# Padding the dispatch rows of both expert FFNs to a 576-byte pitch, and moving three set-up tensors to the early SBUF region

A Trainium2 kernel in raw Bass, reviewed for correctness before it was run.

## The reference

~~~python
import numpy as np
import jax
import jax.numpy as jnp
def _softmax(x, axis=-1):
    return jax.nn.softmax(x, axis=axis)
def _gelu(x):
    return jax.nn.gelu(x, approximate=True)
def _silu(x):
    return jax.nn.silu(x)
def _sigmoid(x):
    return jax.nn.sigmoid(x)
def _layernorm(x, axis=-1, eps=1e-05):
    m = jnp.mean(x, axis=axis, keepdims=True)
    v = jnp.var(x, axis=axis, keepdims=True)
    return (x - m) / jnp.sqrt(v + eps)
def _scatter_add(tgt, idx, src, axis=0):
    return tgt.at[idx].add(src)
def _segment_sum(src, seg, n):
    return jax.ops.segment_sum(src, seg, n)
kernel_name = 'mk_adaln_ffn_d2_seqx_r8_23f270'
def setup_inputs(seed: int=0):
    np.random.seed(seed)
    _w = jnp.asarray
    def _rec_inputs():
        import jax
        import jax.numpy as jnp
        _rk = jax.random.key(seed)
        x = -0.0002919 + 1 * jax.random.normal(jax.random.fold_in(_rk, 1), (2, 512, 128), jnp.float32)
        _lenS = 512 - jax.random.randint(jax.random.fold_in(_rk, 7), (2,), 0, max(1, 512 // 4) + 1, jnp.int32)
        _lenS2 = 512 - jax.random.randint(jax.random.fold_in(_rk, 8), (2,), 0, max(1, 512 // 4) + 1, jnp.int32)
        cond_1024 = 0.0061147 + 1.02565 * jax.random.normal(jax.random.fold_in(_rk, 11), (2, 128), jnp.float32)
        _validS = jnp.arange(512)[None, :] < _lenS[:, None]
        _validS2 = jnp.arange(512)[None, :] < _lenS2[:, None]
        _causal = jnp.tril(jnp.ones((512, 512), dtype=bool))
        mask_Bx1x1xS_ff0 = jnp.where(jnp.ones((2, 1, 1, 512), dtype=bool), 0.0, -1000000000.0).astype(jnp.float32)
        return (x, cond_1024, mask_Bx1x1xS_ff0)
    x, cond_1024, mask_Bx1x1xS_ff0 = _rec_inputs()
    def _L0_cond_setup():
        import jax, jax.numpy as jnp
        import numpy as np
        EMBED = 128
        HEADS = 16
        HDIM = EMBED // HEADS
        MASK_OUT = -10000.0
        def _split_heads(t):
            B, T, _ = t.shape
            return t.reshape(B, T, HEADS, HDIM).transpose(0, 2, 1, 3)
        key = jax.random.key(seed)
        ks = jax.random.split(key, 12)
        B, S = (4, 1023)
        scale = 0.02
        return {'word_hidden_states': jax.random.normal(ks[0], (B, S, EMBED), jnp.float32), 'image_hidden_states': jax.random.normal(ks[1], (B, EMBED), jnp.float32), 'attention_mask': jnp.zeros((B, 1, 1, S), jnp.float32), 'c_attn_w': jax.random.normal(ks[2], (EMBED, 3 * EMBED), jnp.float32) * scale, 'c_attn_b': jnp.zeros((3 * EMBED,), jnp.float32), 'c_proj_w': jax.random.normal(ks[3], (EMBED, EMBED), jnp.float32) * scale, 'c_proj_b': jnp.zeros((EMBED,), jnp.float32), 'uk_w': jax.random.normal(ks[4], (EMBED, EMBED), jnp.float32) * scale, 'uk_b': jnp.zeros((EMBED,), jnp.float32), 'uv_w': jax.random.normal(ks[5], (EMBED, EMBED), jnp.float32) * scale, 'uv_b': jnp.zeros((EMBED,), jnp.float32)}
    _L0_cond_all = _L0_cond_setup()
    _L0_cond_in = {k: v for k, v in _L0_cond_all.items() if k in ('c_attn_w', 'c_attn_b', 'c_proj_w', 'c_proj_b', 'uk_w', 'uk_b', 'uv_w', 'uv_b')}
    del _L0_cond_all
    def _L0_ffn_setup():
        import jax, jax.numpy as jnp
        import numpy as np
        D_MODEL = 128
        D_HIDDEN = 512
        NUM_EXPERT = 8
        TOP_K = 2
        B, N = (1, 1024)
        def _expert_mlp(x, W1, b1, W2, b2, W3, b3):
            h = jax.nn.gelu(jnp.einsum('bnd,dh->bnh', x, W1) + b1, approximate=False)
            h = jax.nn.gelu(jnp.einsum('bnh,hk->bnk', h, W2) + b2, approximate=False)
            return jnp.einsum('bnh,hd->bnd', h, W3) + b3
        key = jax.random.key(seed)
        ks = jax.random.split(key, 8)
        s1 = 1.0 / np.sqrt(D_MODEL)
        s2 = 1.0 / np.sqrt(D_HIDDEN)
        return {'x': jax.random.normal(ks[0], (B, N, D_MODEL), jnp.float32), 'expert_tokens': jax.random.normal(ks[1], (NUM_EXPERT, D_MODEL), jnp.float32), 'W1': jax.random.normal(ks[2], (NUM_EXPERT, D_MODEL, D_HIDDEN), jnp.float32) * s1, 'b1': jnp.zeros((NUM_EXPERT, D_HIDDEN), jnp.float32), 'W2': jax.random.normal(ks[3], (NUM_EXPERT, D_HIDDEN, D_HIDDEN), jnp.float32) * s2, 'b2': jnp.zeros((NUM_EXPERT, D_HIDDEN), jnp.float32), 'W3': jax.random.normal(ks[4], (NUM_EXPERT, D_HIDDEN, D_MODEL), jnp.float32) * s2, 'b3': jnp.zeros((NUM_EXPERT, D_MODEL), jnp.float32)}
    _L0_ffn_all = _L0_ffn_setup()
    _L0_ffn_in = {k: v for k, v in _L0_ffn_all.items() if k in ('expert_tokens', 'W1', 'b1', 'W2', 'b2', 'W3', 'b3')}
    del _L0_ffn_all
    def _L1_cond_setup():
        import jax, jax.numpy as jnp
        import numpy as np
        import math
        IN_F = 128
        OUT_F = 128
        B = 16
        L = 512
        key = jax.random.key(seed)
        k1, k2, k3 = jax.random.split(key, 3)
        Efou = jax.random.normal(k1, (B, L, IN_F), dtype=jnp.float32)
        y = jax.random.normal(k2, (B, IN_F), dtype=jnp.float32)
        weight = jax.random.normal(k3, (1, OUT_F, IN_F, 1), dtype=jnp.float32)
        return {'Efou': Efou, 'y': y, 'weight': weight}
    _L1_cond_all = _L1_cond_setup()
    _L1_cond_in = {k: v for k, v in _L1_cond_all.items() if k in ('weight',)}
    del _L1_cond_all
    def _L1_ffn_setup():
        import jax, jax.numpy as jnp
        import numpy as np
        N_EXP = 8
        TOP_K = 2
        CAPACITY_FACTOR = 1.25
        key = jax.random.key(seed)
        ks = jax.random.split(key, 5)
        B, T, D = (4, 128, 128)
        H = 4 * D
        E = N_EXP
        x = jax.random.normal(ks[0], (B, T, D), jnp.float32)
        gate_w = jax.random.normal(ks[1], (D, E), jnp.float32) * 0.02
        c_fc = jax.random.normal(ks[2], (E, D, H), jnp.float32) * 0.02
        fc_bias = jnp.zeros((E, 1, H), jnp.float32)
        c_proj = jax.random.normal(ks[3], (E, H, D), jnp.float32) * 0.02
        proj_bias = jnp.zeros((E, 1, D), jnp.float32)
        return dict(x=x, gate_w=gate_w, c_fc=c_fc, fc_bias=fc_bias, c_proj=c_proj, proj_bias=proj_bias)
    _L1_ffn_all = _L1_ffn_setup()
    _L1_ffn_in = {k: v for k, v in _L1_ffn_all.items() if k in ('gate_w', 'c_fc', 'fc_bias', 'c_proj', 'proj_bias')}
    del _L1_ffn_all
    return {'x': x, 'cond_1024': cond_1024, 'mask_Bx1x1xS_ff0': mask_Bx1x1xS_ff0, 'L0_cond_c_attn_w': _L0_cond_in['c_attn_w'], 'L0_cond_c_attn_b': _L0_cond_in['c_attn_b'], 'L0_cond_c_proj_w': _L0_cond_in['c_proj_w'], 'L0_cond_c_proj_b': _L0_cond_in['c_proj_b'], 'L0_cond_uk_w': _L0_cond_in['uk_w'], 'L0_cond_uk_b': _L0_cond_in['uk_b'], 'L0_cond_uv_w': _L0_cond_in['uv_w'], 'L0_cond_uv_b': _L0_cond_in['uv_b'], 'L0_ffn_expert_tokens': _L0_ffn_in['expert_tokens'], 'L0_ffn_W1': _L0_ffn_in['W1'], 'L0_ffn_b1': _L0_ffn_in['b1'], 'L0_ffn_W2': _L0_ffn_in['W2'], 'L0_ffn_b2': _L0_ffn_in['b2'], 'L0_ffn_W3': _L0_ffn_in['W3'], 'L0_ffn_b3': _L0_ffn_in['b3'], 'L1_cond_weight': _L1_cond_in['weight'], 'L1_ffn_gate_w': _L1_ffn_in['gate_w'], 'L1_ffn_c_fc': _L1_ffn_in['c_fc'], 'L1_ffn_fc_bias': _L1_ffn_in['fc_bias'], 'L1_ffn_c_proj': _L1_ffn_in['c_proj'], 'L1_ffn_proj_bias': _L1_ffn_in['proj_bias']}
def reference(x, cond_1024, mask_Bx1x1xS_ff0, L0_cond_c_attn_w, L0_cond_c_attn_b, L0_cond_c_proj_w, L0_cond_c_proj_b, L0_cond_uk_w, L0_cond_uk_b, L0_cond_uv_w, L0_cond_uv_b, L0_ffn_expert_tokens, L0_ffn_W1, L0_ffn_b1, L0_ffn_W2, L0_ffn_b2, L0_ffn_W3, L0_ffn_b3, L1_cond_weight, L1_ffn_gate_w, L1_ffn_c_fc, L1_ffn_fc_bias, L1_ffn_c_proj, L1_ffn_proj_bias):
    import jax
    import jax.numpy as jnp
    def _L0_cond_ref(word_hidden_states, image_hidden_states, attention_mask, c_attn_w, c_attn_b, c_proj_w, c_proj_b, uk_w, uk_b, uv_w, uv_b):
        import jax, jax.numpy as jnp
        import numpy as np
        EMBED = 128
        HEADS = 16
        HDIM = EMBED // HEADS
        MASK_OUT = -10000.0
        def _split_heads(t):
            B, T, _ = t.shape
            return t.reshape(B, T, HEADS, HDIM).transpose(0, 2, 1, 3)
        B, S, _ = word_hidden_states.shape
        qkv = word_hidden_states @ c_attn_w + c_attn_b
        q_word, k_word, v_word = jnp.split(qkv, 3, axis=-1)
        img = image_hidden_states[:, None, :]
        k_img = img @ uk_w.T + uk_b
        v_img = img @ uv_w.T + uv_b
        k = jnp.concatenate([k_img, k_word], axis=1)
        v = jnp.concatenate([v_img, v_word], axis=1)
        q = _split_heads(q_word)
        k = _split_heads(k)
        v = _split_heads(v)
        scores = jnp.einsum('bhqd,bhkd->bhqk', q, k) / jnp.sqrt(jnp.float32(HDIM))
        qi = jnp.arange(S)[:, None]
        kj = jnp.arange(S + 1)[None, :]
        causal = kj <= qi + 1
        scores = jnp.where(causal[None, None], scores, jnp.float32(MASK_OUT))
        zero_col = jnp.zeros(attention_mask.shape[:-1] + (1,), attention_mask.dtype)
        mask = jnp.concatenate([zero_col, attention_mask], axis=-1)
        scores = scores + mask
        attn = jax.nn.softmax(scores, axis=-1)
        out = jnp.einsum('bhqk,bhkd->bhqd', attn, v)
        out = out.transpose(0, 2, 1, 3).reshape(B, S, EMBED)
        out = out @ c_proj_w + c_proj_b
        return out
    def _L0_ffn_ref(x, expert_tokens, W1, b1, W2, b2, W3, b3):
        import jax, jax.numpy as jnp
        import numpy as np
        D_MODEL = 128
        D_HIDDEN = 512
        NUM_EXPERT = 8
        TOP_K = 2
        B, N = (1, 1024)
        def _expert_mlp(x, W1, b1, W2, b2, W3, b3):
            h = jax.nn.gelu(jnp.einsum('bnd,dh->bnh', x, W1) + b1, approximate=False)
            h = jax.nn.gelu(jnp.einsum('bnh,hk->bnk', h, W2) + b2, approximate=False)
            return jnp.einsum('bnh,hd->bnd', h, W3) + b3
        scores = jnp.einsum('bnd,ed->bne', x, expert_tokens)
        _, topk_idx = jax.lax.top_k(scores, TOP_K)
        outputs = jnp.zeros_like(x)
        num_expert = W1.shape[0]
        for i in range(num_expert):
            w = jnp.mean((topk_idx == i).astype(x.dtype), axis=-1, keepdims=True)
            y = _expert_mlp(x, W1[i], b1[i], W2[i], b2[i], W3[i], b3[i])
            outputs = outputs + y * w
        return outputs
    def _L1_cond_ref(Efou, y, weight):
        import jax, jax.numpy as jnp
        import numpy as np
        import math
        IN_F = 128
        OUT_F = 128
        B = 16
        L = 512
        b, img_size, in_f = Efou.shape
        out_f = weight.shape[1]
        scale = 1.0 / math.sqrt(in_f)
        w = scale * weight[:, :, :, 0] * y[:, None, :]
        dnorm = jax.lax.rsqrt(jnp.sum(w * w, axis=2, keepdims=True) + 1e-08)
        w = w * dnorm
        E = Efou.reshape(b, in_f, img_size)
        x = jnp.einsum('boi,bil->bol', w, E)
        return x.reshape(b, img_size, out_f)
    def _L1_ffn_ref(x, gate_w, c_fc, fc_bias, c_proj, proj_bias):
        import jax, jax.numpy as jnp
        import numpy as np
        N_EXP = 8
        TOP_K = 2
        CAPACITY_FACTOR = 1.25
        B, T, D = x.shape
        n = B * T
        E, k = (N_EXP, TOP_K)
        cap = int(CAPACITY_FACTOR * n * k / E)
        xt = x.reshape(n, D)
        logits = xt @ gate_w
        top_logits, top_idx = jax.lax.top_k(logits, k)
        masked = jnp.full_like(logits, -jnp.inf)
        masked = masked.at[jnp.arange(n)[:, None], top_idx].set(top_logits)
        router_probs = jax.nn.softmax(masked, axis=-1)
        exp_mask = jax.nn.one_hot(top_idx, E, dtype=jnp.int32)
        exp_mask = jnp.transpose(exp_mask, (1, 0, 2))
        exp_rank = jnp.cumsum(exp_mask.reshape(k * n, E), axis=0) - 1
        exp_rank = exp_rank.reshape(k, n, E)
        exp_mask = exp_mask * (exp_rank < cap).astype(jnp.int32)
        used_capacity = jnp.sum(exp_mask, axis=(0, 1))
        exp_rank = jnp.sum(exp_mask * exp_rank, axis=-1)
        exp_weights = exp_mask.astype(x.dtype) * router_probs[None]
        rank_oh = jax.nn.one_hot(exp_rank, cap, dtype=x.dtype)
        cb_weight = jnp.einsum('kne,knc->nec', exp_weights, rank_oh)
        sec_mask = (cb_weight != 0).astype(x.dtype)
        exp_batches = jnp.einsum('nec,nd->ecd', sec_mask, xt)
        h = jnp.einsum('ecd,edh->ech', exp_batches, c_fc) + fc_bias
        h = jax.nn.gelu(h, approximate=False)
        exp_out = jnp.einsum('ech,ehd->ecd', h, c_proj) + proj_bias
        out = jnp.einsum('nec,ecd->nd', cb_weight, exp_out)
        return out.reshape(B, T, D)
    x = x + _L0_ffn_ref(_L0_cond_ref(x, cond_1024, mask_Bx1x1xS_ff0, L0_cond_c_attn_w, L0_cond_c_attn_b, L0_cond_c_proj_w, L0_cond_c_proj_b, L0_cond_uk_w, L0_cond_uk_b, L0_cond_uv_w, L0_cond_uv_b), L0_ffn_expert_tokens, L0_ffn_W1, L0_ffn_b1, L0_ffn_W2, L0_ffn_b2, L0_ffn_W3, L0_ffn_b3)
    x = x + _L1_ffn_ref(_L1_cond_ref(x, cond_1024, L1_cond_weight), L1_ffn_gate_w, L1_ffn_c_fc, L1_ffn_fc_bias, L1_ffn_c_proj, L1_ffn_proj_bias)
    return x
_drawn_inputs = setup_inputs
def setup_inputs(seed=0):
    import zlib
    import numpy as np
    out = dict(_drawn_inputs(seed))
    spreads = {'L0_cond_c_attn_b': (0.0, 0.615),
     'L0_cond_c_proj_b': (0.0, 0.1),
     'L0_cond_uk_b': (0.0, 0.8),
     'L0_cond_uv_b': (0.0, 0.8),
     'L0_ffn_b1': (0.0, 0.358),
     'L0_ffn_b2': (0.0, 0.1),
     'L0_ffn_b3': (0.0, 0.1),
     'L1_ffn_fc_bias': (0.0, 0.47),
     'L1_ffn_proj_bias': (0.0, 0.1)}
    factors = {'L0_cond_c_attn_w': 2.936, 'L0_cond_uk_w': 8.0, 'L0_cond_uv_w': 5.741, 'L0_ffn_W1': 2.865}
    for name, (base, spread) in spreads.items():
        noise = np.random.default_rng([zlib.crc32(name.encode()), seed]).standard_normal(out[name].shape)
        drawn = base * np.exp(spread * noise) if base else spread * noise
        out[name] = jnp.asarray(drawn.astype(out[name].dtype))
    for name, factor in factors.items():
        out[name] = (out[name] * factor).astype(out[name].dtype)
    return out
~~~

## The kernel before

This version passed the check below.

Parts that the change does not touch are left out, as marked.

~~~python
from contextlib import ExitStack
import concourse.bass as bass
from concourse import mybir
ALU = mybir.AluOpType
ACT = mybir.ActivationFunctionType
F32 = mybir.dt.float32
BF16 = mybir.dt.bfloat16
F16 = mybir.dt.float16
I32 = mybir.dt.int32
U32 = mybir.dt.uint32
AX_X = mybir.AxisListType.X
P = 128
B, S, D = 2, 512, 128
R = S // P
H, HD = 16, 8
G = 4
NG = H // G
KC = S // P
E = 8
HID = 512
HC = HID // P
SM_SCALE = float(HD) ** -0.5
MASKED = -30000.0
Q_PART = (0, 0, 0, 1, 1, 2)
K_PART = (0, 1, 2, 0, 1, 0)
ROWS = len(Q_PART) * HD
MASK_ROW = 64
MAX_ROW = 96
SLOTS = 4
ONES2 = 1.0 + 16256 / 2 ** 23
IMG = 32
LEAD = 7
GATHERED = 3
SLOTS0 = B * S
NB = (2 * B * S + E * (P - 1) + LEAD) // P
CAP = int(1.25 * B * S * 2 / E)
CT = -(-CAP // P)
LAST = CAP - (CT - 1) * P
CLEAR_RUN = 4
N_CLEAR0 = 4
N_CLEAR = 2
IN_UP = 16.0
W_UP = 128.0
DOWN = 1.0 / (IN_UP * W_UP)
PRODUCTS = ((0, 0), (0, 1), (1, 0))
W_TILES = HC * HC + 2 * HC
PAIRS = E // 2
W3_FIRST = HC + (PAIRS - 1) * HC
LAST_PAIR = W3_FIRST + HC
W_RING = 4
DUMP1 = E * CAP
EARLY = 2
PREPARED = 5
ROW_B1, ROW_B2, ROW_FC, ROW_QK, ROW_UK, ROW_PROJ, ROW_UV, ROW_ET, ROW_IMG = (
    0, E * HC, 2 * E * HC, 3 * E * HC, 3 * E * HC + 2, 3 * E * HC + 3, 3 * E * HC + 4,
    3 * E * HC + 5, 3 * E * HC + 5 + E)
N_ROWS = ROW_IMG + B
def score_units():
    out = []
    for kc in range(KC):
        heads = 1 if kc < 2 else kc if kc == 2 else 4
        out += [(kc, heads, j) for j in range(0, G, heads)]
    return out
UNITS = score_units()
NU = len(UNITS)
P_RING = 8
O_RING = 6
LAG = 2
def build(nc, x, cond, mask, attn_w, attn_b, proj_w, proj_b, uk_w, uk_b, uv_w, uv_b,
          et, W1, b1, W2, b2, W3, b3, l1w, gate_w, c_fc, fc_b, c_proj, pr_b, out):
    ctx = ExitStack()
    with ctx:
        def dram(name, shape, dt):
            return nc.dram_tensor(name, shape, dt).ap()
        def sem(name):
            return ctx.enter_context(nc.semaphore(name))
        q_rows_d = [dram(f"q_rows{b}", (ROWS, H, S), BF16) for b in range(B)]
        k_rows_d = [dram(f"k_rows{b}", (ROWS, H, IMG + S), BF16) for b in range(B)]
        FREE1 = 1 + 2 * B * S
        x0_d = dram("x0_slots", (E * SLOTS0, 2 * D + 2), F16)
        x1_d = dram("x1_slots", (DUMP1 + 2 * B * S, D + 1), F32)
        y0_d = dram("y0_rows", (FREE1, D), F32)
        y1_d = dram("y1_rows", (FREE1 + E * CT * P, D), F32)
        def sb(name, shape, dt=F32, stack=ctx):
            return stack.enter_context(nc.sbuf_tensor(name, shape, dt))
        with ExitStack() as pre:
            early = sb("early", [P, 4, H, 32], F32, pre)
            hsel, place, onec, vplace = (early[:, n] for n in range(4))
            k32 = sb("k32", [P, B, IMG + S], F32, pre)
            xT = sb("xT", [P, B, S], F32, pre)
            q32 = sb("q32", [P, B, S], F32, pre)
            part = sb("part", [P, 2 * B, 3, IMG + S], BF16, pre)
            wqkv = sb("wqkv", [P, 3 * D], F32, pre)
            wqk = sb("wqk", [P, 2, D], F32, pre)
            rows_own = sb("rows_own", [P, D], F32, pre)
            mask_sb = sb("mask_sb", [B, S], F32, pre)
            mres = sb("mres", [B, S], F32, pre)
            vb_bc = sb("vb_bc", [P, D], F32, pre)
            cond_bc = sb("cond_bc", [P, B, D], F32, pre)
            res = sb("res", [P, 2, IMG + S], F32, pre)
            lw_sb, sq_sb, uk_sb, uv_sb, ukT, uvT = (
                sb(n, [P, P], F32, pre)[:, :] for n in ("lw", "sq", "uk", "uv", "ukT", "uvT"))
        w2_sb = [[sb(f"w2_sb{k}{q}", [P, E * HID], F16) for q in range(2)] for k in range(HC)]
        zeros = w2_sb[HC - 1][1][:, 2 * 2 * HID:]
        w1_all = [sb(f"w1_sb{q}", [P, E * HID], F16) for q in range(2)]
        w1_sb = [[w1_all[q][:, m * E * P:(m + 1) * E * P] for q in range(2)] for m in range(HC)]
        w_ring = [sb(f"w_ring{n}", [P, E * P]) for n in range(W_RING)]
        x_sb = sb("x_sb", [P, B, R, D])
        sent = sb("sent", [P, B, 2, R, D + 1])
        ident = sb("ident", [P, P])
        identh = sb("identh", [P, P], F16)
        identb = sb("identb", [P, P], BF16)
        tri = sb("tri", [P, P], BF16)
        onesb = sb("onesb", [P, P], BF16)
        cols = sb("cols", [P, N_ROWS])
        gate_sb = sb("gate_sb", [P, E])
        wc_sb = sb("wc_sb", [P, B, P])
        wcT_sb = sb("wcT_sb", [P, B, P])
        iota_e = sb("iota_e", [P, R, E])
        base0 = sb("base0", [P, E])
        tcut = sb("tcut", [1, E, SLOTS0 // P])
        bidx = sb("bidx", [1, NB, E])
        warm = sb("warm", [P, 2])
        dump = sb("dump", [P, 2 * B * R])
        rank_d = sb("rank_d", [P, 2, B, R])
        lg = sb("lg", [P, B, R, E])
        free_row = sb("free_row", [P, E, CT])
        is_free = sb("is_free", [P, CT])
        top_v = sb("top_v", [P, B, R, 8])
        top_i = sb("top_i", [P, B, R, 8], U32)
        top_f = sb("top_f", [P, B, R, 8])
        oh = sb("oh", [P, 2, B, R, E])
        ohsum = sb("ohsum", [P, B, R, E])
        cnt = sb("cnt", [P, 2, B, E])
        cntb = sb("cntb", [P, 2, B, E], BF16)
        rank = sb("rank", [P, 2, B, R, E])
# ... lines 137 to 141 left out
        slot1 = sb("slot1", [P, 2, B, R], I32)
        p_sb = sb("p_sb", [P, 2, B, R])
        dl = sb("dl", [P, B, R])
        th = sb("th", [P, B, R])
        sel = sb("sel", [P, B, R, E])
        slot_no = sb("slot_no", [P, CAP], F16)
        nbge = sb("nbge", [1, E, SLOTS0 // P])
        nblk = sb("nblk", [1, E])
        cumb = sb("cumb", [1, E])
        ended = sb("ended", [1, NB, E])
        endblk = sb("endblk", [1, NB, E])
        tabf = sb("tabf", [1, 5, NB])
        tab = sb("tab", [1, 2, NB], I32)
        with ExitStack() as at:
            p_ring = sb("p_ring", [P, P_RING, S], F32, at)
            o_sb = sb("o_sb", [P, O_RING, S], F32, at)
            onT = sb("onT", [P, R, P], F32, at)
            aT = sb("aT", [P, R, P], F32, at)
            pimg = sb("pimg", [P, 2, S], F32, at)
            mpart = sb("mpart", [B, 3, S], BF16, at)
            zero_row = sb("zero_row", [3, S], BF16, at)
            fill = sb("fill", [P, 3], F32, at)
            mrow = sb("mrow", [3 * G, 2, S], BF16, at)
            on_sb = sb("on_sb", [P, 2, H, HD], F32, at)
            mA = sb("mA", [P, B, KC, H], F32, at)
            qr = sb("qr", [P, SLOTS, G, S], BF16, at)
            kr = sb("kr", [P, SLOTS, G, IMG + S], BF16, at)
            rows_sb = sb("rows_sb", [P, D], F32, at)
            proj_sb = sb("proj_sb", [P, D], F32, at)
            nrm = sb("nrm", [P, B, 8], F32, at)
            causal_a = sb("causal_a", [P, P], BF16, at)
            hmask = sb("hmask", [P, H], F32, at)
            head_of = sb("head_of", [P, H], F32, at)
            v_sb = sb("v_sb", [P, B, KC, H, HD + 1], F32, at)
            vimg = sb("vimg", [P, B], F32, at)
            kimg_bd = sb("kimg_bd", [P, B, H], F32, at)
            vimg_bd = sb("vimg_bd", [P, B, H, 32], F32, at)
            simg = sb("simg", [P, B, KC, H], F32, at)
            negm = sb("negm", [P, KC, G], F32, at)
            mr = sb("mr", [P, KC, G], F32, at)
            mp = sb("mp", [P, KC, 3, G], BF16, at)
            rden = sb("rden", [P, H], F32, at)
        w3_sb = [[sb(f"w3_sb{k}{q}", [P, E * P], F16) for q in range(2)] for k in range(HC)]
        b3_sb = sb("b3_sb", [P, E * D])
        fc_sb = sb("fc_sb", [P, E, HID])
        cp_sb = sb("cp_sb", [P, E, HC, D])
        prb_sb = sb("prb_sb", [P, E, D])
        back = sb("back", [P, 2, B, R, D])
        early0 = back[:, :, :, :, :].rearrange("p k b r d -> p (k b r d)").bitcast(F16)
        onehot0 = early0[:, 0:GATHERED * B * R * P].rearrange("p (i q n) -> p i q n", i=GATHERED, q=B * R)
        xg_lead = early0[:, GATHERED * B * R * P:GATHERED * (B * R * P + 2 * D + 2)].rearrange(
            "p (i n) -> p i n", i=GATHERED)
        id_all = sb("id_all", [P, NB], I32)
        id_now = sb("id_now", [P, 2], I32)
        id1 = sb("id1", [P, E, CT], I32)
        xcT = sb("xcT", [P, B, R, P])
        with ExitStack() as f0:
            xg = sb("xg", [P, 2, 2 * D + 2], F16, f0)
            xgT = sb("xgT", [P, 2, 2, P], F16, f0)
            h32 = sb("h32", [P, 2, HID], F32, f0)
            z32 = sb("z32", [P, HID], F32, f0)
            h1 = sb("h1", [P, 2, 2, HID], F16, f0)
            h2 = sb("h2", [P, 2, 2, HID], F16, f0)
            y_sb = sb("y_sb", [P, 2, D], F32, f0)
        tg = sb("tg", [P, 2, CT, D + 1])
        tgT = sb("tgT", [P, 2, 2, CAP], F16)
        hT = sb("hT", [P, 2, 2, HC, CAP], F16)
        z_sb = [sb(f"z_sb{n}", [P, CT, D]) for n in range(2)]
        z_sb += [w1_sb[n][1].bitcast(F32)[:, 0:CT * D].rearrange("p (c d) -> p c d", c=CT) for n in range(2)]
        fc16, cp16 = ([t[:, :].rearrange("p (e n) -> p e n", e=E) for t in w2_sb[k]] for k in range(2))
        onehot = [t[:, 0:B * R * CAP].rearrange("p (q n) -> p q n", q=B * R)
                  for t in (w2_sb[2][1], w2_sb[3][1])]
        xc16 = [w2_sb[3][0][:, q * B * R * D:(q + 1) * B * R * D].rearrange("p (b n) -> p b n", b=B)
                for q in range(2)]
        tg_early = [w1_sb[e][0].bitcast(F32)[:, 0:CT * (D + 1)].rearrange("p (c d) -> p c d", c=CT)
                    for e in range(EARLY)]
        h1_32 = w2_sb[2][0][:, :].bitcast(F32)[:, 0:HC * CAP].rearrange("p (c n) -> p c n", c=HC)
        def sems(names):
            return [sem(n) for n in names.split()]
# ... lines 221 to 245 left out
        xg_in = [sem(f"xg_in{n}") for n in range(2)]
        lead_in, marked, id_copied = sems("lead_in marked id_copied")
        y_out = [sem(f"y_out{n}") for n in range(2)]
        back_in = [sem(f"back_in{n}") for n in range(B)]
# ... lines 250 to 298 left out
        for n in range(groups + LAG):
            first = a_pieces(n) if n < groups + 1 else []
            if n == groups:
                first = first + tail(0)
            schedule += merged(first, by_group[n - LAG] if n >= LAG else [])
        schedule += tail(1) + [("total",)]
        a_order = [p for p in schedule if p[0] not in ("s", "pv")]
        a_at = {p: i for i, p in enumerate(a_order)}
        pair = [ctx.enter_context(nc.psum_tensor(f"pair{n}", [P, 2, 512], F32)) for n in range(2)]
        single = [ctx.enter_context(nc.psum_tensor(f"bank{n}", [P, 512], F32)) for n in range(4, 8)]
        def bank(n):
            return pair[n // 2][:, n % 2, :] if n < 4 else single[n - 4][:, :]
        FC_BANKS = (2, 3, 6, 7)
        XC_BANKS = ((0, 1), (4, 5))
# ... lines 313 to 320 left out
        def chunk_of(w):
            n, k = divmod(w, NU)
            return n * KC + UNITS[k][0]
        def table(eng, row, first, n):
            _, values = nc.values_load_multi_w_load_instructions(
                tab[0:1, row, bass.ds(first, n)], engines=[eng], min_val=0,
                max_val=(E - 1) if row == 0 else E * SLOTS0 - P,
                skip_runtime_bounds_check_because="the table's values are clamped when it is made")
            return values
# ... lines 330 to 346 left out
        def _(sp):
            sp.dma_start(x_sb[:, :, :, :], x.rearrange("b (p r) d -> p b r d", r=R)).then_inc(x_in, 16)
            for at_row, n, src in (
# ... lines 350 to 357 left out
                    (ROW_IMG, B, cond)):
                sp.dma_start(rows_sb[at_row:at_row + n, :], src).then_inc(rows_in, 16)
            for to, source, signal in (
                    (vb_bc[:, :], attn_b[2 * D:3 * D].partition_broadcast(P), cond_in),
                    (mask_sb[:, :], mask.rearrange("b i j s -> (b i j) s"), mask_in),
# ... lines 363 to 366 left out
                    (gate_sb[:, :], gate_w, misc_in)):
                sp.dma_start(to, source).then_inc(signal, 16)
            def store_parts(b):
                for i in range(2):
                    n = 2 * b + i
                    rows = (k_rows_d if i else q_rows_d)[b].rearrange("(c d) h t -> (d h) c t", d=HD)
                    width = IMG + S if i else S
                    def store(first, last, m, copies):
                        src = part[:, n, m:m + last - first, 0:width] if copies == 1 else (
                            part[:, n, m:m + 1, 0:width].broadcast_to([P, copies, width]))
                        sp.dma_start(rows[:, first:last], src).then_inc(rows_out[n], 16)
                    sp.wait_ge(hi_ready, n + 1)
                    store(*((5, 6, 0, 1) if i else (0, 3, 0, 3)))
# ... lines 380 to 382 left out
                    store(*((0, 3, 0, 1) if i else (5, 6, 2, 1)))
            def load_mask(b, first, last, signal):
                for m in range(3):
                    sp.dma_start(kr[MASK_ROW + m:MASK_ROW + m + 1, first:last, :, IMG:].rearrange("p s j t -> p (s j) t"),
                                 mpart[b:b + 1, m:m + 1, :].broadcast_to([1, (last - first) * G, S])
                                 ).then_inc(signal, 16)
            def rows_stored(b):
                sp.wait_ge(rows_out[2 * b], 48)
# ... lines 391 to 399 left out
                heads = slice(g * G, (g + 1) * G)
                sp.dma_start(qr[0:ROWS, n % SLOTS], q_rows_d[b][:, heads, :]).then_inc(qk_in[n % SLOTS], 16)
                sp.dma_start(kr[0:ROWS, n % SLOTS], k_rows_d[b][:, heads, :]).then_inc(qk_in[n % SLOTS], 16)
            def store_max(n):
                sp.wait_ge(a_used, a_at[("maxT", n)] + 1)
                for m in range(3):
                    sp.dma_start(qr[MAX_ROW + m:MAX_ROW + m + 1, n % SLOTS], mrow[m * G:(m + 1) * G, n % 2, :]
                                 ).then_inc(max_in[n % SLOTS], 16)
            store_parts(0)
            sp.wait_ge(filled, 2)
            sp.wait_ge(trimmed, 1)
            sp.wait_ge(mask_ready, 1)
            load_mask(0, 0, SLOTS, masked)
            rows_stored(0)
            load_rows(0)
            load_rows(1)
            store_parts(1)
            load_rows(2)
            load_rows(3)
            rows_stored(1)
            for n in range(groups):
                store_max(n)
                if 0 < n and n + SLOTS - 1 < groups:
                    load_rows(n + SLOTS - 1)
            def load_block(i, first):
                s = i % 2
                sp.wait_ge(xgT_ready, i - 1)
                sp.dma_start(xg[:, s], x0_d[bass.ds(first, P), :]
                             ).then_inc(xg_in[s], 16)
            def collect(src, signals):
                by_token = src[1:FREE1].rearrange("(k b p r) d -> k b p r d", k=2, b=B, r=R)
                for b in range(B):
                    for k in range(2):
                        sp.dma_start(back[:, k, b], by_token[k, b]).then_inc(signals[b], 16)
            sp.wait_ge(a_done, a_at[("on", B - 1, R - 1)] + 1)
            sp.dma_start(b3_sb[:, :], b3.rearrange("e d -> (e d)").partition_broadcast(P)).then_inc(b3_in, 16)
            sp.wait_ge(a_used, len(a_order))
            sp.wait_ge(sent0, 16 * B * R * 2)
            for i in range(GATHERED, GATHERED + 2):
                load_block(i, i * SLOTS0)
            for i in range(GATHERED):
                sp.dma_start(xg_lead[:, i, :], x0_d[i * SLOTS0:i * SLOTS0 + P, :]).then_inc(lead_in, 16)
            for i in range(GATHERED + 2, LEAD):
                load_block(i, i * SLOTS0)
            sp.wait_ge(tab_ready, 1)
            for i in range(LEAD, NB):
                load_block(i, *table(mybir.EngineType.SP, 1, i, 1))
            for s in range(2):
                sp.wait_ge(y_out[s], 16 * ((NB - s + 1) // 2))
            collect(y0_d, back_in)
            def load_expert(e, to, signal):
                if e >= EARLY + 2:
                    sp.wait_ge(tgT_ready, e - 1)
                whole = e * CAP + (CT - 1) * P
                sp.dma_start(to[:, 0:CT - 1], x1_d[e * CAP:whole, :]
                             .rearrange("(c p) d -> p c d", p=P)).then_inc(signal, 16)
                sp.dma_start(to[0:LAST, CT - 1], x1_d[whole:whole + LAST, :]).then_inc(signal, 16)
            sp.wait_ge(sent1, 16 * B * R * 2)
            for e in (EARLY, EARLY + 1, *range(EARLY), *range(EARLY + 2, E)):
                if e < EARLY:
                    load_expert(e, tg_early[e], early_in)
                else:
                    load_expert(e, tg[:, e % 2], tg_in[e % 2])
            for s in range(4):
                sp.wait_ge(z_out[s], 16 * CT * (E // 4))
            collect(y1_d, back1_in)
            for b in range(B):
                sp.wait_ge(r_ready, b + 1)
                sp.dma_start(out[b].rearrange("(p r) d -> p r d", r=R), x_sb[:, b]).then_inc(out_sent, 16)
            sp.wait_ge(out_sent, 16 * B)
        @block.gpsimd
        def _(pool):
            step = stepper(pool, pool_step)
            step(pool.memset(fill[:, :], 0.0))
            step(pool.memset(fill[MASK_ROW:MASK_ROW + 3, 1:2], ONES2))
            pool.memset(fill[MAX_ROW:MAX_ROW + 3, 2:3], ONES2).then_inc(fill_ready, 1)
            pool.wait_ge(fill_ready, 1)
            step(pool.memset(ident[:, :], 0.0))
            pool.affine_select(out=ident[:, :], in_=ident[:, :], compare_op=ALU.not_equal, fill=1.0, base=0,
                               pattern=[[-1, P]], channel_multiplier=1).then_inc(ident_ready, 1)
            for t, v in ((identb, 0.0), (identh, 0.0), (causal_a, 0.0), (tri, 1.0),
                         (onesb, 1.0), (hmask, 1.0)):
                last = pool.memset(t[:, :], v)
            pool.memset(zero_row[:, :], 0.0)
# ... lines 484 to 490 left out
            pool.affine_select(out=tri[:, :], in_=tri[:, :], compare_op=ALU.is_ge, fill=0.0, base=-1,
                               pattern=[[1, P]], channel_multiplier=-1)
            step(pool.affine_select(out=hmask[:, :], in_=hmask[:, :], compare_op=ALU.is_ge, fill=0.0,
                                    base=0, pattern=[[-HD, H]], channel_multiplier=1))
            step(pool.affine_select(out=hmask[:, :], in_=hmask[:, :], compare_op=ALU.is_ge, fill=0.0,
                                    base=HD - 1, pattern=[[HD, H]], channel_multiplier=-1))
            pool.tensor_copy(hsel[:, :, 0], hmask[:, :])
            pool.affine_select(out=place[:, :, 0:HD], in_=place[:, :, 0:HD], compare_op=ALU.not_equal,
                               fill=1.0, base=0, pattern=[[-HD, H], [-1, HD]], channel_multiplier=1)
# ... lines 500 to 502 left out
            any_f = {"allow_small_or_imprecise_dtypes": True}
            pool.iota(slot_no[:, :], [[1, CAP]], base=1, channel_multiplier=0, **any_f)
            pool.iota(iota_e[:, :, :], [[0, R], [1, E]], base=0, channel_multiplier=0, **any_f)
            pool.iota(base0[:, :], [[SLOTS0, E]], base=0, channel_multiplier=0, **any_f)
            step(pool.iota(tcut[:, :, :], [[0, E], [P, SLOTS0 // P]], base=0, channel_multiplier=0, **any_f))
            pool.memset(tcut[:, 0:LEAD, 0], float(2 * B * S))
            pool.iota(bidx[:, :, :], [[1, NB], [0, E]], base=-LEAD, channel_multiplier=0, **any_f)
            for b in range(B):
                for k in range(2):
                    pool.iota(sent[:, b, k].bitcast(I32)[:, :, D], [[1, R]], base=1 + (k * B + b) * S,
                              channel_multiplier=R)
            pool.iota(free_row[:, :, :], [[CT * P, E], [P, CT]], base=FREE1, channel_multiplier=1, **any_f)
            pool.iota(dump[:, :], [[P, 2 * B * R]], base=DUMP1, channel_multiplier=1, **any_f).then_inc(consts, 1)
            pool.wait_ge(mask_in, 16)
            step(pool.tensor_copy(mpart[:, 0, :], mask_sb[:, :]))
            step(pool.tensor_tensor(mres[:, :], mask_sb[:, :], mpart[:, 0, :], ALU.subtract))
            step(pool.tensor_copy(mpart[:, 1, :], mres[:, :]))
            pool.tensor_tensor(mpart[:, 2, :], mres[:, :], mpart[:, 1, :], ALU.subtract).then_inc(mask_ready, 1)
            pool.wait_ge(filled, 2)
            pool.memset(kr[MAX_ROW:MAX_ROW + 3, :, :, 1:IMG], 0.0).then_inc(trimmed, 1)
            def load_weights(n):
                if n >= W_RING:
                    pool.wait_ge(w_lo, n - W_RING + 1)
                source = w_tile(n)[0]
                pool.dma_start(w_ring[n % W_RING][:, :].rearrange("p (e n) -> p e n", e=source.shape[1]), source
                               ).then_inc(w_in[n % W_RING], 16)
            pool.wait_ge(qk_in[1], 32)
            for n in range(W_RING):
                load_weights(n)
            x0_clear = x0_d.rearrange("(h p n w) c -> h p n (w c)", h=N_CLEAR0, p=P, w=CLEAR_RUN)
            run = CLEAR_RUN * (2 * D + 2)
            def cut(n, k):
                v, w = s_index(n, k), p_index(n, k)
                kc, heads, _ = UNITS[k - 1]
                width = S - kc * P
                probs = p_ring[:, w % P_RING, 0:heads * width].rearrange("p (h t) -> p h t", h=heads)[:, :, 0:P]
                pool.wait_ge(exp_done, v + 1)
                pool.affine_select(out=probs, in_=probs, compare_op=ALU.is_ge, fill=0.0, base=0,
                                   pattern=[[0, heads], [1, P]], channel_multiplier=-1).then_inc(cut_ready, 1)
            for piece in schedule:
                if piece[0] != "s" or piece[2] == 0:
                    continue
                _, n, k = piece
                for tile in range(W_RING, W3_FIRST):
                    if load_at[tile - W_RING] == s_index(n, k):
                        load_weights(tile)
                        if tile < W_RING + N_CLEAR0:
                            pool.dma_start(x0_clear[tile - W_RING], zeros[:, 0:run].rearrange("p (o c) -> p o c", o=1)
                                           .broadcast_to([P, x0_clear.shape[2], run])).then_inc(zero0_out, 16)
                cut(n, k)
            def dispatch(b, k, slots, dst, signal):
                for r in range(R):
                    row = sent[:, b, k, r, :]
                    pool.indirect_dma_start(
                        dst, bass.IndirectOffsetOnAxis(ap=slots[:, k, b, r:r + 1], axis=0),
                        row.bitcast(F16) if dst is x0_d else row, None).then_inc(signal, 16)
            for n in range(W3_FIRST, LAST_PAIR):
                load_weights(n)
# ... lines 561 to 563 left out
            for k in range(2):
                dispatch(0, k, slot0, x0_d, sent0)
            load_weights(LAST_PAIR)
            pool.wait_ge(slot_ready, 2)
            for k in range(2):
                dispatch(1, k, slot0, x0_d, sent0)
            load_weights(LAST_PAIR + 1)
            for i in range(NB):
# ... lines 572 to 584 left out
                if i == 0:
                    pool.wait_ge(lead_in, 16 * GATHERED)
                pool.wait_ge(y_ready, i + 1)
                ids = id_now[:, i % 2:i % 2 + 1] if i >= GATHERED - 1 else xg_lead[:, i, 2 * D:].bitcast(I32)
                pool.indirect_dma_start(
                    y0_d, bass.IndirectOffsetOnAxis(ap=ids, axis=0),
                    y_sb[:, i % 2, :], None).then_inc(y_out[i % 2], 16)
            for n in range(2 * B):
                k, b = divmod(n, B)
                if n < 2:
                    pool.wait_ge(xc_ready, 2 * (n + 1))
                    pool.wait_ge(slot1_ready, n + 1)
                dispatch(b, k, slot1, x1_d, sent1)
            for e in range(E):
                pool.wait_ge(z_ready, e + 1)
                if e < EARLY:
                    pool.wait_ge(id_ready, e + 1)
                for c in range(CT):
                    k = P if c < CT - 1 else LAST
                    pool.indirect_dma_start(
                        y1_d, bass.IndirectOffsetOnAxis(ap=id1[0:k, e, c:c + 1], axis=0),
                        z_sb[e % 4][0:k, c, :], None).then_inc(z_out[e % 4], 16)
        @block.scalar
        def _(act):
# ... lines 609 to 612 left out
            for t, col in ((qr, 1), (kr, 2)):
# ... lines 614 to 616 left out
                if col == 1:
# ... lines 618 to 621 left out
                    own = slice(ROW_QK, ROW_UK + 1)
                    act.copy(rows_own[own, :].rearrange("p (d h) -> p d h", h=H), by_dim(rows_sb[own, :])
                             ).then_inc(own_ready, 1)
            x1_clear = x1_d[0:DUMP1].rearrange("(p n w) d -> p n (w d)", p=P, n=4)
            y1_clear = y1_d[1:FREE1].rearrange("(p n w) d -> p n (w d)", p=P, n=2)
            act.wait_ge(zeroed, 1)
# ... lines 628 to 670 left out
            for n in range(W3_FIRST, LAST_PAIR):
                high_part(n)
            def hidden_units(i, e, got, to, bias_row, done):
                for c in range(HC):
                    ins = act.activation(to[:, c * P:(c + 1) * P], got[:, c * P:(c + 1) * P], ACT.Gelu,
                                         bias=cols[:, bass.ds(e * HC + (bias_row + c), 1)], scale=DOWN)
                ins.then_inc(done, 1)
            def gelu1(i, e):
# ... lines 679 to 710 left out
            for b in range(B):
# ... lines 712 to 714 left out
                for k in range(2):
                    act.copy(sent[:, b, k, :, 0:D],
                             bank(XC_BANKS[b][0]).rearrange("p (r d) -> p r d", d=D)
                             ).then_inc(xc_ready, 1)
                act.activation(xc16[0][:, b], bank(XC_BANKS[b][0]), ACT.Copy, scale=IN_UP).then_inc(xc_hi, 1)
            for e in range(EARLY):
                act.wait_ge(early_done, 2 * e + 1)
                if e >= 2:
                    act.wait_ge(fc_done, (e - 1) * HC)
                act.copy(tgT[:, e % 2, 0, :], bank(0)[:, 0:CAP]).then_inc(tgT_hi, 1)
            act.wait_ge(dl_ready, 1)
            act.activation(th[:, :, :], dl[:, :, :], ACT.Tanh, scale=0.5).then_inc(th_ready, 1)
            for e in range(E):
                for c in range(HC):
                    act.wait_ge(fc_done, e * HC + c + 1)
                    if e and c % 2 == 0:
                        act.wait_ge(hT_ready, 2 * e - 1 + c // 2)
                    act.activation(h1_32[:, c, :], bank(FC_BANKS[c])[:, 0:CAP], ACT.Gelu,
                                   bias=cols[:, ROW_FC + e * HC + c:ROW_FC + e * HC + c + 1], scale=DOWN
                                   ).then_inc(hid_done, 1)
# ... lines 735 to 748 left out
        def _(pe):
# ... lines 750 to 757 left out
            pe.wait_ge(uk_in, 32)
            tr(bank(2)[:, 0:N_ROWS], rows_sb[0:N_ROWS, :], ident[0:N_ROWS, 0:N_ROWS])
            own = slice(ROW_QK, ROW_UK + 1)
            pe.wait_ge(own_ready, 1)
# ... lines 762 to 806 left out
            def score(n, t, hp):
# ... lines 808 to 812 left out
                for i in range(2):
                    j = 2 * hp + i
                    to = a_bank(("score", n, t, hp))[:, i, :]
                    mm(to[:, 0:n_keys], qr[:, n % SLOTS, j, t * P:(t + 1) * P],
                       kr[:, n % SLOTS, j, IMG:IMG + n_keys], start=True, stop=False)
                    ins = mm(to[:, t * P:n_keys], identb[:, :], causal_a[:, :], start=False, stop=True)
                return ins
            def second_scores(n, k):
                v = s_index(n, k)
                to = bank(4 + v % 3)
                if v >= 3:
                    pe.wait_ge(exp_done, v - 2)
                if k == 0:
                    pe.wait_ge(max_in[n % SLOTS], 48 * (n // SLOTS + 1))
                    for j in range(G):
                        ins = mm(to[32 * j:32 * (j + 1), :], kr[:, n % SLOTS, j, 0:IMG], qr[:, n % SLOTS, j, :],
                                 start=True, stop=True, tile_position=(0, 32 * j))
                    return ins
                kc, heads, j0 = UNITS[k - 1]
                width = S - kc * P
                for i in range(heads):
                    ins = mm(to[:, i * width:(i + 1) * width],
                             kr[:, n % SLOTS, j0 + i, IMG + kc * P:IMG + (kc + 1) * P],
                             qr[:, n % SLOTS, j0 + i, kc * P:], start=True, stop=True, skip_group_check=True)
# ... lines 837 to 856 left out
            for piece in schedule:
# ... lines 858 to 864 left out
                if a_at[piece] >= 2:
                    pe.wait_ge(a_used, a_at[piece] - 1)
                to = a_bank(piece)[:, 0, :]
                if kind == "score":
                    ins = score(*arg)
                elif kind == "maxT":
                    pe.wait_ge(m_parts, arg[0] + 1)
                    to = to.bitcast(BF16)
                    for t in range(KC):
                        ins = tr(to[0:3 * G, t * P:(t + 1) * P], mp[:, t, :, :].rearrange("p m h -> p (m h)"),
                                 identb[:, :])
                elif kind == "on":
                    b, r = arg
                    pe.wait_ge(o_ready, (b + 1) * NG)
                    for g in range(NG):
                        ins = tr(to[:, g * P:(g + 1) * P], o_sb[:, (b * NG + g) % O_RING, r::R], ident[:, :])
                elif kind == "onT":
                    b, r = arg
                    pe.wait_ge(a_used, a_at[("on", b, r)] + 1)
                    ins = tr(to[:, 0:P], on_sb[:, r % 2].rearrange("p h d -> p (h d)"), ident[:, :])
                elif kind == "aT":
                    b, = arg
                    pe.wait_ge(misc_in, 32)
                    pe.wait_ge(a_used, a_at[("onT", b, R - 1)] + 1)
                    ins = mm(to, proj_sb[:, :], onT[:, :, :].rearrange("p r q -> p (r q)"), start=True, stop=True)
                elif kind == "a":
                    b, = arg
                    pe.wait_ge(a_used, a_at[("aT", b)] + 1)
                    for r in range(R):
                        ins = tr(to[:, r * P:(r + 1) * P], aT[:, r, :], ident[:, :])
                elif kind == "route":
                    b, = arg
# ... lines 897 to 1076 left out
        def _(dve):
# ... lines 1078 to 1169 left out
            def low_part(n):
# ... lines 1171 to 1175 left out
                dve.scalar_tensor_tensor(out=lo, in0=w_ring[n % W_RING][:, :], scalar=W_UP, in1=hi,
                                         op0=ALU.mult, op1=ALU.subtract).then_inc(w_lo, 1)
            def maxima(n, first, last):
                b, g = divmod(n, NG)
                mine = slice(g * G, (g + 1) * G)
# ... lines 1181 to 1383 left out
            for i in range(NB):
                if i == GATHERED - 1:
                    dve.wait_ge(lead_in, 16 * GATHERED)
                    copy(id_all[:, i:i + 1], xg_lead[:, i, 2 * D:].bitcast(I32)).then_inc(id_copied, 1)
                    dve.wait_ge(id_copied, 1)
                copy_z(i)
# ... lines 1390 to 1422 left out
            def choices(b):
# ... lines 1424 to 1428 left out
                copy(cntb[:, :, b, :], cnt[:, :, b, :]).then_inc(cnt1_ready, 1)
            def slots(first, last, got):
                n = last - first
                sets = "p k b r e -> p (k b) r e"
# ... lines 1433 to 1468 left out
            def copy_low(e):
                dve.wait_ge(early_done, 2 * e + 2)
                dve.wait_ge(tgT_hi, e + 1)
                if e >= 2:
                    dve.wait_ge(fc_done, (e - 1) * HC)
                copy(tgT[:, e % 2, 1, :], bank(1)[:, 0:CAP]).then_inc(tgT_ready, 1)
            def result_rows(e, ids):
                step(ts(is_free[:, :], ids, 0.0, None, ALU.is_equal))
# ... lines 1477 to 1494 left out
            def add_bias(e):
                dve.wait_ge(z_done, e + 1)
                if e >= 4:
                    dve.wait_ge(z_out[e % 4], 16 * CT * (e // 4))
                got = bank(4 + e % 2)
                dve.scalar_tensor_tensor(out=z_sb[e % 4][:, 0:CT - 1, :],
# ... lines 1501 to 1554 left out
_INS = ['x', 'cond_1024', 'mask_Bx1x1xS_ff0', 'L0_cond_c_attn_w', 'L0_cond_c_attn_b', 'L0_cond_c_proj_w',
# ... lines 1556 to 1559 left out
_OUTS = [((B, S, D), 'float32')]
def kernel(**inputs):
# ... lines 1562 to 1567 left out
    for name in _INS:
        a = _np.ascontiguousarray(inputs[name])
        arrays[f"in_{name}_dram"] = a
        args.append(nc.dram_tensor(f"in_{name}_dram", a.shape, _mybir.dt.from_np(a.dtype), kind="ExternalInput").ap())
    for i, (shape, dtype) in enumerate(_OUTS):
        dt = _mybir.dt.from_np(_np.dtype(dtype))
        args.append(nc.dram_tensor(f"out_{i}_dram", shape, dt, kind="ExternalOutput").ap())
# ... lines 1575 to 1578 left out
~~~

## The change

The rows that carry a token and its id into the expert slots grow from 516 to 576 bytes, so each row in `x0_d` and `x1_d` starts on a 64-byte multiple. `sent` takes the same row length so one scatter descriptor covers a whole row, and the loads slice out only the payload. To pay for the larger `sent`, `rows_sb`, `hmask` and `head_of` move from the attention region to the `pre` region, whose bytes the weight tiles reuse later.

~~~diff
--- before.py
+++ after.py
@@ -48,8 +48,11 @@
 W3_FIRST = HC + (PAIRS - 1) * HC
 LAST_PAIR = W3_FIRST + HC
 W_RING = 4
 DUMP1 = E * CAP
+ROW_BYTES = 576
+ROW16 = ROW_BYTES // 2
+ROW32 = ROW_BYTES // 4
 EARLY = 2
 PREPARED = 5
 ROW_B1, ROW_B2, ROW_FC, ROW_QK, ROW_UK, ROW_PROJ, ROW_UV, ROW_ET, ROW_IMG = (
     0, E * HC, 2 * E * HC, 3 * E * HC, 3 * E * HC + 2, 3 * E * HC + 3, 3 * E * HC + 4,
@@ -76,10 +79,10 @@
             return ctx.enter_context(nc.semaphore(name))
         q_rows_d = [dram(f"q_rows{b}", (ROWS, H, S), BF16) for b in range(B)]
         k_rows_d = [dram(f"k_rows{b}", (ROWS, H, IMG + S), BF16) for b in range(B)]
         FREE1 = 1 + 2 * B * S
-        x0_d = dram("x0_slots", (E * SLOTS0, 2 * D + 2), F16)
-        x1_d = dram("x1_slots", (DUMP1 + 2 * B * S, D + 1), F32)
+        x0_d = dram("x0_slots", (E * SLOTS0, ROW16), F16)
+        x1_d = dram("x1_slots", (DUMP1 + 2 * B * S, ROW32), F32)
         y0_d = dram("y0_rows", (FREE1, D), F32)
         y1_d = dram("y1_rows", (FREE1 + E * CT * P, D), F32)
         def sb(name, shape, dt=F32, stack=ctx):
             return stack.enter_context(nc.sbuf_tensor(name, shape, dt))
@@ -92,8 +95,11 @@
             part = sb("part", [P, 2 * B, 3, IMG + S], BF16, pre)
             wqkv = sb("wqkv", [P, 3 * D], F32, pre)
             wqk = sb("wqk", [P, 2, D], F32, pre)
             rows_own = sb("rows_own", [P, D], F32, pre)
+            head_of = sb("head_of", [P, H], F32, pre)
+            hmask = sb("hmask", [P, H], F32, pre)
+            rows_sb = sb("rows_sb", [P, D], F32, pre)
             mask_sb = sb("mask_sb", [B, S], F32, pre)
             mres = sb("mres", [B, S], F32, pre)
             vb_bc = sb("vb_bc", [P, D], F32, pre)
             cond_bc = sb("cond_bc", [P, B, D], F32, pre)
@@ -105,9 +111,9 @@
         w1_all = [sb(f"w1_sb{q}", [P, E * HID], F16) for q in range(2)]
         w1_sb = [[w1_all[q][:, m * E * P:(m + 1) * E * P] for q in range(2)] for m in range(HC)]
         w_ring = [sb(f"w_ring{n}", [P, E * P]) for n in range(W_RING)]
         x_sb = sb("x_sb", [P, B, R, D])
-        sent = sb("sent", [P, B, 2, R, D + 1])
+        sent = sb("sent", [P, B, 2, R, ROW32])
         ident = sb("ident", [P, P])
         identh = sb("identh", [P, P], F16)
         identb = sb("identb", [P, P], BF16)
         tri = sb("tri", [P, P], BF16)
@@ -165,14 +171,11 @@
             on_sb = sb("on_sb", [P, 2, H, HD], F32, at)
             mA = sb("mA", [P, B, KC, H], F32, at)
             qr = sb("qr", [P, SLOTS, G, S], BF16, at)
             kr = sb("kr", [P, SLOTS, G, IMG + S], BF16, at)
-            rows_sb = sb("rows_sb", [P, D], F32, at)
             proj_sb = sb("proj_sb", [P, D], F32, at)
             nrm = sb("nrm", [P, B, 8], F32, at)
             causal_a = sb("causal_a", [P, P], BF16, at)
-            hmask = sb("hmask", [P, H], F32, at)
-            head_of = sb("head_of", [P, H], F32, at)
             v_sb = sb("v_sb", [P, B, KC, H, HD + 1], F32, at)
             vimg = sb("vimg", [P, B], F32, at)
             kimg_bd = sb("kimg_bd", [P, B, H], F32, at)
             vimg_bd = sb("vimg_bd", [P, B, H, 32], F32, at)
@@ -423,9 +426,9 @@
                     load_rows(n + SLOTS - 1)
             def load_block(i, first):
                 s = i % 2
                 sp.wait_ge(xgT_ready, i - 1)
-                sp.dma_start(xg[:, s], x0_d[bass.ds(first, P), :]
+                sp.dma_start(xg[:, s], x0_d[bass.ds(first, P), 0:2 * D + 2]
                              ).then_inc(xg_in[s], 16)
             def collect(src, signals):
                 by_token = src[1:FREE1].rearrange("(k b p r) d -> k b p r d", k=2, b=B, r=R)
                 for b in range(B):
@@ -437,9 +440,9 @@
             sp.wait_ge(sent0, 16 * B * R * 2)
             for i in range(GATHERED, GATHERED + 2):
                 load_block(i, i * SLOTS0)
             for i in range(GATHERED):
-                sp.dma_start(xg_lead[:, i, :], x0_d[i * SLOTS0:i * SLOTS0 + P, :]).then_inc(lead_in, 16)
+                sp.dma_start(xg_lead[:, i, :], x0_d[i * SLOTS0:i * SLOTS0 + P, 0:2 * D + 2]).then_inc(lead_in, 16)
             for i in range(GATHERED + 2, LEAD):
                 load_block(i, i * SLOTS0)
             sp.wait_ge(tab_ready, 1)
             for i in range(LEAD, NB):
@@ -450,11 +453,11 @@
             def load_expert(e, to, signal):
                 if e >= EARLY + 2:
                     sp.wait_ge(tgT_ready, e - 1)
                 whole = e * CAP + (CT - 1) * P
-                sp.dma_start(to[:, 0:CT - 1], x1_d[e * CAP:whole, :]
+                sp.dma_start(to[:, 0:CT - 1], x1_d[e * CAP:whole, 0:D + 1]
                              .rearrange("(c p) d -> p c d", p=P)).then_inc(signal, 16)
-                sp.dma_start(to[0:LAST, CT - 1], x1_d[whole:whole + LAST, :]).then_inc(signal, 16)
+                sp.dma_start(to[0:LAST, CT - 1], x1_d[whole:whole + LAST, 0:D + 1]).then_inc(signal, 16)
             sp.wait_ge(sent1, 16 * B * R * 2)
             for e in (EARLY, EARLY + 1, *range(EARLY), *range(EARLY + 2, E)):
                 if e < EARLY:
                     load_expert(e, tg_early[e], early_in)
@@ -529,9 +532,9 @@
             pool.wait_ge(qk_in[1], 32)
             for n in range(W_RING):
                 load_weights(n)
             x0_clear = x0_d.rearrange("(h p n w) c -> h p n (w c)", h=N_CLEAR0, p=P, w=CLEAR_RUN)
-            run = CLEAR_RUN * (2 * D + 2)
+            run = CLEAR_RUN * ROW16
             def cut(n, k):
                 v, w = s_index(n, k), p_index(n, k)
                 kc, heads, _ = UNITS[k - 1]
                 width = S - kc * P
~~~

## The check

The check is the build for the chip, then a run in the instruction-level simulator with its race detector on. The run must end, and the outputs must be finite and agree with the reference within bounds. The ways it can end:

A. it passes
B. a data race: two accesses to the same memory (SBUF, PSUM or DRAM) that nothing orders, a PSUM bank conflict among them
C. a semaphore race: a wait that different increments can meet, or an increment or clear that is not ordered with a wait and can change what the wait sees
D. deadlock or hang: instructions wait on each other for ever, whether the build finds the cycle, the simulator stops, or the run times out
E. NaN or inf turns up in an output or on the way
F. wrong values: finite, but they differ from the reference by more than the check allows
G. a read of memory that was never written or still holds another tile's data, or an access out of bounds
H. the build refuses the kernel: no space, an operand or instruction that the hardware rules do not allow, or a check of the builder such as low-precision accumulation
I. the chip stops the program with an error

## The review, before the run

**Row layout.** 576 bytes is 288 F16 or 144 F32, so `ROW16` and `ROW32` agree. The scatter sends `sent[:, b, k, r, :]`: 144 F32 into `x1_d`, and 288 F16 after `bitcast` into `x0_d`. Both match the new row lengths. The id stays in word `D`, which is F16 elements 256 and 257, and every load takes `0:2 * D + 2` or `0:D + 1`. `xg`, `xg_lead` and `tg` keep their shapes. Slicing before `.rearrange("(c p) d -> p c d", p=P)` is legal, since only dim 0 is split.

**Clears.** `x0_clear` has 8192 / (4·128·4) = 4 runs of 4·288 = 1152 F16, and `run` follows. `zeros` holds 2048 F16, so it fits. `x1_clear` becomes 5·144 = 720 F32 against 1024 available. `y1_clear` runs are 8·128 = 1024 F32, so that clear already needs all of `zeros`. The code issuing the ACT clears is not shown. It needs to take its width from the AP, because a literal `D + 1` there would be refused.

**Padding in `sent` (least trusted).** The visible writers are the iota into column `D` and `act.copy(sent[:, b, k, :, 0:D], ...)`. Words 129..143 appear never to be written. `sent` lies around byte 102400, beyond the reach of `pre` (about 50.5 KB), so the padding holds the simulator's NaN. `dispatch` copies it to DRAM. No visible load reads it back: `load_block`, the lead loads and `load_expert` all stop at the payload, and dump rows are never read. NaN therefore cannot reach arithmetic or the output. It fails only if the simulator objects to a DMA that moves NaN bytes.

**Aliasing of the moved tensors.** By allocation order, `head_of`, `hmask` and `rows_sb` sit at bytes 36864..37504. That is inside `w2_sb[2][0]` from element 2048, the third expert pair, apparently weight tile 14.
- `rows_sb` is read by the PE transpose into `bank(2)` and the ACT copy into `rows_own`, both set-up work.
- `hmask` is read by Pool for `hsel`. Any block-diagonal image key built from the masks is also needed before the first maxima.
- Tile 14 is loaded well inside the `schedule` loop. The first weight load already waits `pool.wait_ge(qk_in[1], 32)`, which lies behind the first batch's q/k projections.

A hidden late reader of `hmask` or `head_of` would be a race if nothing orders it against the weight tile's write, but none is visible.

**Tensors shifted by 640 bytes.**
- `mres` now reaches into `w2_sb[2][1]` pair 0. Its last access signals `mask_ready`; SP waits for that before `load_rows(1)`, hence before `qk_in[1]` and every weight tile.
- `uv_sb` now reaches into `w2_sb[3][0]` pair 0. It is consumed to make `uvT`, which lay in that same tile before.
- `res`, `cond_bc`, `lw_sb` and `sq_sb` move to the same or later tiles.

**SBUF space.** `sent` grows by 960 bytes and the attention region shrinks by 640, so the attention peak rises by 320. After attention the tail grows by 960. My sums put the two regions at about 88864 and 88824 bytes above the persistent tensors, so they are nearly balanced. The total is near 212 KB plus the hidden declarations, against the about 208 KiB (about 213 KB) that the Trainium skill's SBUF page gives as usable. It is tight, but the chosen moves look sized to fit.

**Semaphores.** No increment, wait or trip count changes. There are still 16 dispatches per FFN against `16 * B * R * 2`, and the load counts are the same. `sent` is reused under the same waits. Scatter offsets follow the row length of the destination AP.

**Numerics.** Payload and arithmetic are unchanged.

Chances: A 0.54, B 0.06, C 0.01, D 0.01, E 0.11, F 0.02, G 0.16, H 0.08, I 0.01.

Forecast: A

## The result

The version read memory that it had not written, or went out of bounds.

~~~text
RuntimeError: Attempt to read data for sbuf tensor sent (id: 43) accessed memory that's partially uninitialized
~~~

## The repair

A later version passed the same check. Against the failing version:

~~~diff
--- before.py
+++ after.py
@@ -504,18 +504,19 @@
             pool.affine_select(out=at_one, in_=at_one, compare_op=ALU.not_equal, fill=1.0, base=0,
                                pattern=[[0, NG], [-32, G]], channel_multiplier=1)
             any_f = {"allow_small_or_imprecise_dtypes": True}
             pool.iota(slot_no[:, :], [[1, CAP]], base=1, channel_multiplier=0, **any_f)
             pool.iota(iota_e[:, :, :], [[0, R], [1, E]], base=0, channel_multiplier=0, **any_f)
             pool.iota(base0[:, :], [[SLOTS0, E]], base=0, channel_multiplier=0, **any_f)
             step(pool.iota(tcut[:, :, :], [[0, E], [P, SLOTS0 // P]], base=0, channel_multiplier=0, **any_f))
             pool.memset(tcut[:, 0:LEAD, 0], float(2 * B * S))
             pool.iota(bidx[:, :, :], [[1, NB], [0, E]], base=-LEAD, channel_multiplier=0, **any_f)
+            pool.memset(sent[:, :, :, :, D + 1:], 0.0)
             for b in range(B):
                 for k in range(2):
                     pool.iota(sent[:, b, k].bitcast(I32)[:, :, D], [[1, R]], base=1 + (k * B + b) * S,
                               channel_multiplier=R)
             pool.iota(free_row[:, :, :], [[CT * P, E], [P, CT]], base=FREE1, channel_multiplier=1, **any_f)
             pool.iota(dump[:, :], [[P, 2 * B * R]], base=DUMP1, channel_multiplier=1, **any_f).then_inc(consts, 1)
             pool.wait_ge(mask_in, 16)
             step(pool.tensor_copy(mpart[:, 0, :], mask_sb[:, :]))
             step(pool.tensor_tensor(mres[:, :], mask_sb[:, :], mpart[:, 0, :], ALU.subtract))
~~~

## Why

**What was left unwritten.** The change widens `sent` from `[P, B, 2, R, D + 1]` to `[P, B, 2, R, ROW32]`. With D = 128, a row goes from 129 words to 576 / 4 = 144 words. The visible writers of `sent` did not grow with it:
- the iota `sent[:, b, k].bitcast(I32)[:, :, D]` writes word 128, the token id;
- `act.copy(sent[:, b, k, :, 0:D], ...)` writes words 0..127 for the second FFN.

The lines that fill the payload for the first FFN are left out above. Nothing shown writes words 129..143. That is 15 words in each of the 2·2·4 = 16 rows of a partition, or 960 bytes, which is exactly the amount by which `sent` grew.

**The read that meets it.** `dispatch` sets `row = sent[:, b, k, r, :]` and hands it to `pool.indirect_dma_start`, as F16 when `dst is x0_d`. Before the change that AP covered 129 words, each with a writer. After it, the same text covers 144 words.

In Pool order the first whole-row read shown is `dispatch(0, k, slot0, x0_d, sent0)` with k = 0 and r = 0. By then its row should hold 129 written words and 15 unwritten ones. That is what "accessed memory that's partially uninitialized" says of `sent`. The simulator stops at the source read of the DMA, so what later becomes of the bytes plays no part.

**The repair.** It is one line: `pool.memset(sent[:, :, :, :, D + 1:], 0.0)`. It writes words 129..143 of every row, just ahead of the iotas that write word 128. It stands far ahead of the first `dispatch` in the Pool stream.

One memset serves both FFNs. There are 16 scatters for each, and no writer shown touches those words again. The version with this line passed, and the race detector reported nothing about its order against the scatters.

This is a cure: the scatter now moves only defined bytes. It changes no result that can be seen in the code, because the loads take `0:2 * D + 2` or `0:D + 1` and leave the padding in DRAM.

**What has nothing to do with it.** The repair leaves these as the change made them, and the later version passes with them:
- the wider `x0_d` and `x1_d`, and `run = CLEAR_RUN * ROW16`;
- the sliced loads in `load_block`, the lead loads and `load_expert`;
- the move of `rows_sb`, `hmask` and `head_of` into `pre`.

**Not settled.** The message names the tensor but not the instruction. That the first scatter is the reader is inferred from the code shown, where every other visible access to `sent` is a write. Scattering only the payload of each row would also avoid the read, but it would give up the 576-byte descriptor (not run).

## On a chip

On a chip the padding would hold whatever bytes SBUF had there, and the scatter would carry them into the unused tail of the rows in `x0_d` and `x1_d`. Every visible load stops at the payload, so the output would not change. This rests on the code shown; nothing shown says that a chip objects to such a read.

## The review in hindsight

The review found the place, called it least trusted, and had the numbers: "Words 129..143 appear never to be written" and "`dispatch` copies it to DRAM". The step that went wrong came next: "It fails only if the simulator objects to a DMA that moves NaN bytes." It followed the NaN forward to arithmetic and the output, found no path, and gave G only 0.16.

It left that condition open and bet, without checking, that a read counts only when its value is used. A DMA source is a read in its own right, and a read of never-written memory is a failure of its own here, separate from NaN reaching an output.

Two lines side by side show this before any run: `row = sent[:, b, k, r, :]` takes all 144 words, while the writers shown stop at `0:D` and `D`. The DRAM side also pointed the way: `x0_clear` and `run` were widened to clear the full 288-element row, and no matching line was added for `sent`.

Its checks of the moved tensors, the clears, the load slices and the semaphores agree with the later version, which kept all of them and passed.

## What to carry to other kernels

When a change pads a buffer's row, list every writer and every reader of that buffer again: a reader that takes the whole row with `:` grows by itself, while writers with explicit bounds do not. A DMA that carries padding out of SBUF is a read of that padding, and the simulator refuses it if the bytes were never written, even when no later load uses them. A memset of the padding can supply those bytes; check that it is ordered before the first transfer, not merely earlier in the text, and whether any later writer touches those words.
